# A change to a kernel

A Trainium2 kernel in raw Bass. Each change is traced through the code before it is run; then its result is given, and at the end why.

## The inputs

From the reference program:

~~~python
kernel_name = 'mk_rec_standalone_d1_rec_r8_fbc810'
_drawn_inputs = setup_inputs
def setup_inputs(seed: int=0):
    np.random.seed(seed)
    _w = jnp.asarray
    def _rec_inputs():
        import jax
        import jax.numpy as jnp
        _rk = jax.random.key(seed)
        r_target_key = -0.00154741 + 1.00114 * jax.random.normal(jax.random.fold_in(_rk, 1), (512, 64), jnp.float32)
        r_item_keys = -0.00010897 + 0.999902 * jax.random.normal(jax.random.fold_in(_rk, 2), (512, 200, 64), jnp.float32)
        r_item_values = 0.000157846 + 1.00013 * jax.random.normal(jax.random.fold_in(_rk, 3), (512, 200, 64), jnp.float32)
        r_mask = jax.random.randint(jax.random.fold_in(_rk, 4), (512, 200), 0, 2, jnp.int32)
        return (r_target_key, r_item_keys, r_item_values, r_mask)
    r_target_key, r_item_keys, r_item_values, r_mask = _rec_inputs()
    def _L0_rec_setup():
        import jax, jax.numpy as jnp
        import numpy as np
        B, L, D = (512, 200, 64)
        key = jax.random.key(seed)
        ks = jax.random.split(key, 7)
        target_key = jax.random.normal(ks[0], (B, D), dtype=jnp.float32)
        item_keys = jax.random.normal(ks[1], (B, L, D), dtype=jnp.float32)
        item_values = jax.random.normal(ks[2], (B, L, D), dtype=jnp.float32)
        mask = jax.random.randint(ks[3], (B, L), 0, 2, dtype=jnp.int32)
        scale = 1.0 / np.sqrt(D)
        W_target = jax.random.uniform(ks[4], (D, D), jnp.float32, -scale, scale)
        W_item = jax.random.uniform(ks[5], (D, D), jnp.float32, -scale, scale)
        W_value = jax.random.uniform(ks[6], (D, D), jnp.float32, -scale, scale)
        return {'target_key': target_key, 'item_keys': item_keys, 'item_values': item_values, 'mask': mask, 'W_target': W_target, 'W_item': W_item, 'W_value': W_value}
    _L0_rec_all = _L0_rec_setup()
    _L0_rec_in = {k: v for k, v in _L0_rec_all.items() if k in ('W_target', 'W_item', 'W_value')}
    del _L0_rec_all
    return {'r_target_key': r_target_key, 'r_item_keys': r_item_keys, 'r_item_values': r_item_values, 'r_mask': r_mask, 'L0_rec_W_target': _L0_rec_in['W_target'], 'L0_rec_W_item': _L0_rec_in['W_item'], 'L0_rec_W_value': _L0_rec_in['W_value']}
def setup_inputs(seed=0):
    import zlib
    import numpy as np
    out = dict(_drawn_inputs(seed))
    spreads = {}
    factors = {}
    for name, (base, spread) in spreads.items():
        noise = np.random.default_rng([zlib.crc32(name.encode()), seed]).standard_normal(out[name].shape)
        drawn = base * np.exp(spread * noise) if base else spread * noise
        out[name] = jnp.asarray(drawn.astype(out[name].dtype))
    for name, factor in factors.items():
        out[name] = (out[name] * factor).astype(out[name].dtype)
    return out
~~~

## The kernel

This version passes the check below.

~~~python
from contextlib import ExitStack
import concourse.bass as bass
from concourse import mybir
ALU = mybir.AluOpType
ACT = mybir.ActivationFunctionType
F32 = mybir.dt.float32
AX_X = mybir.AxisListType.X
P = 128
GRP = 4
GU = P // GRP
PAIRS = GU // 2
NT = 4
PAIRS_T = PAIRS // NT
FULL = 128
HALF = 64
EIGHTH = 8
HALVES = PAIRS // 2
HALVES_T = HALVES // NT
PITCH = GU + 2
PITCH_H = GU + 4
MASKED = 1.0e8
def masked_attention_kernel(nc, w_query, targets, w_value_cols, mask_rows, keys, values, out):
    B, D = out.shape
    L = mask_rows.shape[2]
    NBLK = B // P
    KB = L
    VB = 2 * D
    N_FULL = PAIRS_T * GRP
    N_HALF = HALVES_T * GRP
    KCOLS = N_FULL * KB
    VCOLS = (N_FULL + N_HALF + 1) * VB
    assert FULL + HALF + EIGHTH == L and 2 * D == P and B % P == 0
    CUT = N_FULL * VB
    out_blocks = out.rearrange("(n u) d -> n u d", u=P)
    with ExitStack() as ctx:
        def sb(name, shape, dt=F32):
            return ctx.enter_context(nc.sbuf_tensor(name, shape, dt))
        def psum(name, shape):
            return ctx.enter_context(nc.psum_tensor(name, shape, F32))
        def sem(name):
            return ctx.enter_context(nc.semaphore(name))
        key_ring = sb("key_ring", [P, NT, KCOLS])
        value_ring = sb("value_ring", [P, NT, VCOLS])
        w_query_sb = sb("w_query_sb", [D, 2, D])
        targets_sb = sb("targets_sb", [D, B])
        w_value_t = sb("w_value_t", [D, D])
        w_both = sb("w_both", [D, 2 * D])
        mask_sb = sb("mask_sb", [P, NBLK, L], mask_rows.dtype)
        mask_bias = sb("mask_bias", [P, NBLK, L])
        ident = sb("ident", [P, P])
        own_pair = sb("own_pair", [P, PAIRS, 2])
        pick = sb("pick", [P, 2, P])
        sta_query = sb("sta_query", [P, GRP, PAIRS, PITCH])
        sta_full = sb("sta_full", [P, GRP, PAIRS, PITCH])
        sta_half = sb("sta_half", [P, GRP, HALVES, PITCH_H])
        sta_eighth = sb("sta_eighth", [P, GRP, PAIRS, 2])
        biased = sb("biased", [P, L])
        neg_max = sb("neg_max", [P, 1])
        expd = sb("expd", [P, L])
        half_twice = sb("half_twice", [P, 2, HALF])
        eighth_again = sb("eighth_again", [P, PAIRS, EIGHTH])
        exp_sum = sb("exp_sum", [P, NBLK])
        inv_sum = sb("inv_sum", [P, NBLK])
        context = sb("context", [P, 2, D])
        context_t = sb("context_t", [D, P])
        result = sb("result", [P, NBLK, D])
        ps_query = psum("ps_query", [P, B])
        ps_scores = psum("ps_scores", [P, 512])
        ps_turn_full = psum("ps_turn_full", [P, 512])
        ps_turn_rest = psum("ps_turn_rest", [P, 512])
        ps_context = psum("ps_context", [P, 512])
        ps_small = psum("ps_small", [P, 512])
        ps_full_t = ps_turn_full[:, 0:P]
        ps_half_t = ps_turn_rest[:, 0:P]
        ps_eighth_t = ps_turn_rest[:, P:2 * P]
        ps_w_both = ps_small[0:D, 256:256 + 2 * D]
        ps_context_t = ps_small[0:D, 0:P]
        ps_project = ps_small[:, P:P + D]
        s_w_query = sem("s_w_query")
        s_targets = sem("s_targets")
        s_w_value = sem("s_w_value")
        s_mask = sem("s_mask")
        s_key = [sem(f"s_key{s}") for s in range(NT)]
        s_value = [sem(f"s_value{s}") for s in range(NT)]
        s_value_rest = sem("s_value_rest")
        s_key_used = sem("s_key_used")
        s_value_used = sem("s_value_used")
        s_fill = sem("s_fill")
        s_ident = sem("s_ident")
        s_pick = sem("s_pick")
        s_own = sem("s_own")
        s_query_zero = sem("s_query_zero")
        s_full_zero = sem("s_full_zero")
        s_half_zero = sem("s_half_zero")
        s_both = sem("s_both")
        s_both_copied = sem("s_both_copied")
        s_query = sem("s_query")
        s_sta_even = sem("s_sta_even")
        s_sta_odd = sem("s_sta_odd")
        s_mask_bias = sem("s_mask_bias")
        s_biased = sem("s_biased")
        s_neg_max = sem("s_neg_max")
        s_exp = sem("s_exp")
        s_half_twice = sem("s_half_twice")
        s_eighth_again = sem("s_eighth_again")
        s_inv_sum = sem("s_inv_sum")
        s_turn_full = sem("s_turn_full")
        s_turn_rest = sem("s_turn_rest")
        s_sta_full = sem("s_sta_full")
        s_sta_rest = sem("s_sta_rest")
        s_context = sem("s_context")
        s_context_t = sem("s_context_t")
        s_context_t_copied = sem("s_context_t_copied")
        s_project = sem("s_project")
        s_result = sem("s_result")
        s_stored = sem("s_stored")
        block = ctx.enter_context(nc.Block())
        @block.sync
        def _(sp):
            for n in range(NBLK):
                for s in range(NT):
                    if n > 0:
                        sp.wait_ge(s_key_used, NT * (n - 1) + s + 1)
                    sp.dma_start(key_ring[:, s, :], keys[n * NT + s]).then_inc(s_key[s], 16)
                for s in range(NT):
                    if n > 0:
                        sp.wait_ge(s_value_used, NT * (n - 1) + s + 1)
                    tile = values[n * NT + s]
                    if n == NBLK - 1 and s == NT - 1:
                        sp.dma_start(value_ring[:, s, 0:CUT], tile[:, 0:CUT]).then_inc(s_value[s], 16)
                        sp.dma_start(value_ring[:, s, CUT:], tile[:, CUT:]).then_inc(s_value_rest, 16)
                    else:
                        sp.dma_start(value_ring[:, s, :], tile).then_inc(s_value[s], 16)
        @block.gpsimd
        def _(pool):
            nc.gpsimd.memset(ident[:], 0.0).then_inc(s_fill, 1)
            pool.wait_ge(s_fill, 1)
            nc.gpsimd.affine_select(out=ident[:], in_=ident[:], compare_op=ALU.not_equal, fill=1.0, base=0,
                                    pattern=[[-1, P]], channel_multiplier=1).then_inc(s_ident, 1)
            nc.gpsimd.memset(own_pair[:], 1.0).then_inc(s_fill, 1)
            pool.wait_ge(s_fill, 2)
            nc.gpsimd.affine_select(out=own_pair[:], in_=own_pair[:], compare_op=ALU.is_ge, fill=0.0, base=0,
                                    pattern=[[-EIGHTH, PAIRS], [0, 2]], channel_multiplier=1).then_inc(s_fill, 1)
            pool.wait_ge(s_fill, 3)
            nc.gpsimd.affine_select(out=own_pair[:], in_=own_pair[:], compare_op=ALU.is_ge, fill=0.0,
                                    base=EIGHTH - 1, pattern=[[EIGHTH, PAIRS], [0, 2]],
                                    channel_multiplier=-1).then_inc(s_own, 1)
            nc.gpsimd.memset(sta_full[:], 0.0).then_inc(s_full_zero, 1)
            nc.gpsimd.memset(sta_half[:], 0.0).then_inc(s_half_zero, 1)
            nc.gpsimd.memset(pick[:], 0.0).then_inc(s_fill, 1)
            pool.wait_ge(s_fill, 4)
            for e in range(2):
                nc.gpsimd.affine_select(out=pick[:, e, e::2], in_=pick[:, e, e::2], compare_op=ALU.not_equal,
                                        fill=1.0, base=-e, pattern=[[-2, P // 2]],
                                        channel_multiplier=1).then_inc(s_pick, 1)
            for n in range(NBLK):
                pool.wait_ge(s_exp, n + 1)
                if n > 0:
                    pool.wait_ge(s_turn_rest, n)
                nc.gpsimd.tensor_copy(half_twice[:], expd[:, FULL:FULL + HALF].unsqueeze(1).to_broadcast([P, 2, HALF])) \
                    .then_inc(s_half_twice, 1)
        @block.scalar
        def _(act):
            act.dma_start(w_query_sb[:], w_query).then_inc(s_w_query, 16)
            act.dma_start(targets_sb[:], targets).then_inc(s_targets, 16)
            act.dma_start(mask_sb[:], mask_rows).then_inc(s_mask, 16)
            act.dma_start(w_value_t[:], w_value_cols).then_inc(s_w_value, 16)
            act.wait_ge(s_both, 1)
            nc.scalar.mul(w_both[:], ps_w_both, float(D) ** -0.5).then_inc(s_both_copied, 1)
            def place_odd_queries(n):
                if n == 0:
                    act.wait_ge(s_query_zero, 1)
                    act.wait_ge(s_query, 1)
                else:
                    act.wait_ge(s_query, 2)
                    act.wait_ge(s_key_used, NT * n)
                users = ps_query[D:P, n * P:(n + 1) * P].rearrange("p (g i e) -> p g i e", g=GRP, e=2)
                nc.scalar.copy(sta_query[D:P, :, :, 1], users[:, :, :, 1]).then_inc(s_sta_odd, 1)
            def exponentials(n):
                act.wait_ge(s_neg_max, n + 1)
                if n > 0:
                    act.wait_ge(s_turn_full, n)
                    act.wait_ge(s_half_twice, n)
                    act.wait_ge(s_eighth_again, n)
                nc.scalar.activation(expd[:], biased[:], ACT.Exp, bias=neg_max[:, 0:1], scale=1.0,
                                     accum_out=exp_sum[:, n:n + 1]).then_inc(s_exp, 1)
            def place_full(n):
                if n == 0:
                    act.wait_ge(s_full_zero, 1)
                act.wait_ge(s_turn_full, n + 1)
                nc.scalar.copy(sta_full[:, :, :, 0:2], ps_full_t.rearrange("p (g i e) -> p g i e", g=GRP, e=2)) \
                    .then_inc(s_sta_full, 1)
            def turn_context(n):
                act.wait_ge(s_context_t, n + 1)
                nc.scalar.copy(context_t[:], ps_context_t).then_inc(s_context_t_copied, 1)
            def finish(n):
                act.wait_ge(s_project, n + 1)
                act.wait_ge(s_inv_sum, n + 1)
                nc.scalar.activation(result[:, n, :], ps_project, ACT.Copy, scale=inv_sum[:, n:n + 1]) \
                    .then_inc(s_result, 1)
                act.wait_ge(s_result, n + 1)
                act.dma_start(out_blocks[n], result[:, n, :]).then_inc(s_stored, 16)
            place_odd_queries(0)
            for n in range(NBLK):
                if n > 0:
                    turn_context(n - 1)
                    finish(n - 1)
                exponentials(n)
                place_full(n)
                if n < NBLK - 1:
                    place_odd_queries(n + 1)
            turn_context(NBLK - 1)
            finish(NBLK - 1)
            act.wait_ge(s_stored, 16 * NBLK)
        @block.vector
        def _(dve):
            nc.vector.memset(sta_query[:], 0.0).then_inc(s_query_zero, 1)
            def place_even_queries(n):
                if n == 0:
                    dve.wait_ge(s_query_zero, 1)
                    dve.wait_ge(s_query, 1)
                else:
                    dve.wait_ge(s_query, 2)
                    dve.wait_ge(s_key_used, NT * n)
                users = ps_query[0:D, n * P:(n + 1) * P].rearrange("p (g i e) -> p g i e", g=GRP, e=2)
                nc.vector.tensor_copy(sta_query[0:D, :, :, 0], users[:, :, :, 0]).then_inc(s_sta_even, 1)
            def shift(n):
                dve.wait_ge(s_key_used, NT * (n + 1))
                if n == 0:
                    dve.wait_ge(s_mask_bias, 1)
                else:
                    dve.wait_ge(s_exp, n)
                nc.vector.tensor_tensor(biased[:], ps_scores[:, 0:L], mask_bias[:, n, :], ALU.add) \
                    .then_inc(s_biased, 1)
                dve.wait_ge(s_biased, n + 1)
                nc.vector.tensor_reduce(neg_max[:], biased[:], AX_X, ALU.max, negate=True).then_inc(s_neg_max, 1)
            def repeat_eighth(n):
                dve.wait_ge(s_exp, n + 1)
                if n > 0:
                    dve.wait_ge(s_turn_rest, n)
                nc.vector.tensor_copy(eighth_again[:],
                                      expd[:, FULL + HALF:L].unsqueeze(1).to_broadcast([P, PAIRS, EIGHTH])) \
                    .then_inc(s_eighth_again, 1)
            def place_rest(n):
                if n == 0:
                    dve.wait_ge(s_half_zero, 1)
                    dve.wait_ge(s_own, 1)
                dve.wait_ge(s_turn_rest, n + 1)
                halves = ps_half_t.rearrange("p (g h e) -> p g h e", g=GRP, e=4)
                nc.vector.tensor_copy(sta_half[0:HALF, :, :, 0:2], halves[0:HALF, :, :, 0:2]).then_inc(s_sta_rest, 1)
                nc.vector.tensor_copy(sta_half[HALF:P, :, :, 2:4], halves[HALF:P, :, :, 2:4]).then_inc(s_sta_rest, 1)
                nc.vector.tensor_tensor(
                    sta_eighth[:].rearrange("p g i e -> p g (i e)"), ps_eighth_t.rearrange("p (g m) -> p g m", g=GRP),
                    own_pair[:].rearrange("p i e -> p (i e)").unsqueeze(1).to_broadcast([P, GRP, GU]),
                    ALU.mult).then_inc(s_sta_rest, 1)
            def invert_sum(n):
                dve.wait_ge(s_exp, n + 1)
                nc.vector.reciprocal(inv_sum[:, n:n + 1], exp_sum[:, n:n + 1]).then_inc(s_inv_sum, 1)
            def take_context(n):
                dve.wait_ge(s_value_used, NT * (n + 1))
                if n > 0:
                    dve.wait_ge(s_context_t, n)
                nc.vector.tensor_copy(context[:], ps_context[:, 0:VB].rearrange("p (e d) -> p e d", e=2)) \
                    .then_inc(s_context, 1)
            place_even_queries(0)
            dve.wait_ge(s_mask, 16)
            nc.vector.tensor_scalar(mask_bias[:], mask_sb[:], -1.0, MASKED, ALU.add, ALU.mult).then_inc(s_mask_bias, 1)
            for n in range(NBLK):
                shift(n)
                repeat_eighth(n)
                place_rest(n)
                invert_sum(n)
                if n < NBLK - 1:
                    place_even_queries(n + 1)
                take_context(n)
        @block.tensor
        def _(pe):
            pe.wait_ge(s_w_query, 16)
            nc.tensor.matmul(ps_w_both, w_query_sb[:, 0, :],
                             w_query_sb[:, 1, :].unsqueeze(1).to_broadcast([D, 2, D]),
                             start=True, stop=True).then_inc(s_both, 1)
            pe.wait_ge(s_both_copied, 1)
            pe.wait_ge(s_targets, 16)
            nc.tensor.matmul(ps_query[:, 0:P], w_both[:], targets_sb[:, 0:P], start=True, stop=True) \
                .then_inc(s_query, 1)
            def window(sta, pitch, g, i):
                return sta[:, g].rearrange("p i c -> p (i c)")[:, i * GU:(i + 1) * GU]
            def score(n, s):
                pe.wait_ge(s_key[s], 16 * (n + 1))
                if s == 0:
                    pe.wait_ge(s_sta_even, n + 1)
                    pe.wait_ge(s_sta_odd, n + 1)
                    if n > 0:
                        pe.wait_ge(s_biased, n)
                for k in range(PAIRS_T):
                    for g in range(GRP):
                        c = (k * GRP + g) * KB
                        last = nc.tensor.matmul(
                            ps_scores[g * GU:(g + 1) * GU, 0:L], window(sta_query, PITCH, g, s * PAIRS_T + k),
                            key_ring[:, s, c:c + KB], start=s == 0 and k == 0,
                            stop=s == NT - 1 and k == PAIRS_T - 1)
                last.then_inc(s_key_used, 1)
            def turn_weights(n):
                if n == 0:
                    pe.wait_ge(s_ident, 1)
                pe.wait_ge(s_exp, n + 1)
                nc.tensor.transpose(ps_full_t, expd[:, 0:FULL], ident[:]).then_inc(s_turn_full, 1)
                if n > 0:
                    pe.wait_ge(s_sta_rest, 3 * n)
                pe.wait_ge(s_half_twice, n + 1)
                nc.tensor.transpose(ps_half_t, half_twice[:].rearrange("p r l -> p (r l)"), ident[:])
                pe.wait_ge(s_eighth_again, n + 1)
                nc.tensor.transpose(ps_eighth_t, eighth_again[:].rearrange("p r l -> p (r l)"), ident[:]) \
                    .then_inc(s_turn_rest, 1)
            def weigh(n, s):
                pe.wait_ge(s_value[s], 16 * (n + 1))
                if s == 0:
                    pe.wait_ge(s_sta_full, n + 1)
                    if n > 0:
                        pe.wait_ge(s_context, n)
                for k in range(PAIRS_T):
                    for g in range(GRP):
                        c = (k * GRP + g) * VB
                        nc.tensor.matmul(ps_context[g * GU:(g + 1) * GU, 0:VB],
                                         window(sta_full, PITCH, g, s * PAIRS_T + k), value_ring[:, s, c:c + VB],
                                         start=s == 0 and k == 0, stop=False)
                if s == 0:
                    pe.wait_ge(s_sta_rest, 3 * (n + 1))
                if n == NBLK - 1 and s == NT - 1:
                    pe.wait_ge(s_value_rest, 16)
                c = (N_FULL + N_HALF) * VB
                nc.tensor.matmul(ps_context[s * GU:(s + 1) * GU, 0:VB],
                                 sta_eighth[:, s].rearrange("p i e -> p (i e)"), value_ring[:, s, c:c + VB],
                                 start=False, stop=False)
                for k in range(HALVES_T):
                    for g in range(GRP):
                        c = (N_FULL + k * GRP + g) * VB
                        last = nc.tensor.matmul(
                            ps_context[g * GU:(g + 1) * GU, 0:VB], window(sta_half, PITCH_H, g, s * HALVES_T + k),
                            value_ring[:, s, c:c + VB], start=False, stop=s == NT - 1 and k == HALVES_T - 1)
                last.then_inc(s_value_used, 1)
            def pick_context(n):
                if n == 0:
                    pe.wait_ge(s_pick, 2)
                pe.wait_ge(s_context, n + 1)
                nc.tensor.matmul(ps_context_t, context[:, 0, :], pick[:, 0, :], start=True, stop=False)
                nc.tensor.matmul(ps_context_t, context[:, 1, :], pick[:, 1, :], start=False, stop=True) \
                    .then_inc(s_context_t, 1)
            def project(n):
                if n == 0:
                    pe.wait_ge(s_w_value, 16)
                else:
                    pe.wait_ge(s_result, n)
                pe.wait_ge(s_context_t_copied, n + 1)
                nc.tensor.matmul(ps_project, context_t[:], w_value_t[:], start=True, stop=True).then_inc(s_project, 1)
            for n in range(NBLK):
                for s in range(NT):
                    score(n, s)
                    if n == 0 and s == 0:
                        nc.tensor.matmul(ps_query[:, P:B], w_both[:], targets_sb[:, P:B], start=True, stop=True) \
                            .then_inc(s_query, 1)
                    if n > 0 and s == 0:
                        pick_context(n - 1)
                    if n > 0 and s == 1:
                        project(n - 1)
                turn_weights(n)
                for s in range(NT):
                    weigh(n, s)
            pick_context(NBLK - 1)
            project(NBLK - 1)
def kernel(**inputs):
    import numpy as np
    import concourse.bacc as bacc
    from concourse.bass_utils import run_bass_kernel_spmd
    target, mask = np.asarray(inputs["r_target_key"]), np.asarray(inputs["r_mask"])
    B, L = mask.shape
    D = target.shape[1]
    NBLK = B // P
    tiles = NBLK * NT
    k = np.asarray(inputs["r_item_keys"]).reshape(NBLK, GRP, NT, PAIRS_T, 2, L, D)
    k = k.transpose(0, 2, 4, 6, 3, 1, 5).reshape(tiles, P, PAIRS_T * GRP * L)
    v = np.asarray(inputs["r_item_values"]).reshape(NBLK, GRP, PAIRS, 2, L, D)
    full = v[..., 0:FULL, :].reshape(NBLK, GRP, NT, PAIRS_T, 2, FULL, D)
    full = full.transpose(0, 2, 5, 3, 1, 4, 6).reshape(tiles, P, PAIRS_T * GRP * 2 * D)
    half = v[..., FULL:FULL + HALF, :].reshape(NBLK, GRP, NT, HALVES_T, 2, 2, HALF, D)
    half = half.transpose(0, 2, 4, 6, 3, 1, 5, 7).reshape(tiles, P, HALVES_T * GRP * 2 * D)
    eighth = v[..., FULL + HALF:L, :].transpose(0, 1, 2, 4, 3, 5).reshape(tiles, P, 2 * D)
    arrays = {
        "w_query": np.stack([inputs["L0_rec_W_target"], inputs["L0_rec_W_item"]], axis=1),
        "targets": target.T,
        "w_value_cols": np.asarray(inputs["L0_rec_W_value"]).T,
        "mask_rows": mask.reshape(NBLK, P, L).transpose(1, 0, 2),
        "keys": k,
        "values": np.concatenate([full, half, eighth], axis=2),
    }
    arrays = {name: np.ascontiguousarray(a) for name, a in arrays.items()}
    nc = bacc.Bacc("TRN2", target_bir_lowering=False, num_devices=1)
    args = [nc.dram_tensor(name, a.shape, mybir.dt.from_np(a.dtype), kind="ExternalInput").ap()
            for name, a in arrays.items()]
    out = nc.dram_tensor("out", target.shape, F32, kind="ExternalOutput").ap()
    masked_attention_kernel(nc, *args, out)
    r = run_bass_kernel_spmd(nc, [arrays], core_ids=[0])
    return r.results[0]["out"]
~~~

## The check

Each version is built for the chip and then run in the instruction-level simulator with its race detector on. The run must end, and the outputs must be finite and agree with the reference within bounds. A version can fail by a data race, a semaphore race, a deadlock, NaN or inf, wrong values, a read of memory that it has not written, or a refusal by the build. The simulator fills memory that was never written with NaN and refuses most reads of bytes that still belong to an earlier tile.

## Change 1, to the kernel above

~~~diff
--- before.py
+++ after.py
@@ -19,6 +19,7 @@
 PITCH = GU + 2
 PITCH_H = GU + 4
 MASKED = 1.0e8
+CHAINS = 2
 def masked_attention_kernel(nc, w_query, targets, w_value_cols, mask_rows, keys, values, out):
     B, D = out.shape
     L = mask_rows.shape[2]
@@ -27,7 +28,8 @@
     VB = 2 * D
     N_FULL = PAIRS_T * GRP
     N_HALF = HALVES_T * GRP
-    KCOLS = N_FULL * KB
+    DT = D // NT
+    KCOLS = DT * KB
     VCOLS = (N_FULL + N_HALF + 1) * VB
     assert FULL + HALF + EIGHTH == L and 2 * D == P and B % P == 0
     CUT = N_FULL * VB
@@ -44,16 +46,17 @@
         w_query_sb = sb("w_query_sb", [D, 2, D])
         targets_sb = sb("targets_sb", [D, B])
         w_value_t = sb("w_value_t", [D, D])
-        w_both = sb("w_both", [D, 2 * D])
+        w_both = sb("w_both", [D, D])
         mask_sb = sb("mask_sb", [P, NBLK, L], mask_rows.dtype)
         mask_bias = sb("mask_bias", [P, NBLK, L])
         ident = sb("ident", [P, P])
         own_pair = sb("own_pair", [P, PAIRS, 2])
         pick = sb("pick", [P, 2, P])
-        sta_query = sb("sta_query", [P, GRP, PAIRS, PITCH])
+        query = sb("query", [P, NBLK, D])
         sta_full = sb("sta_full", [P, GRP, PAIRS, PITCH])
         sta_half = sb("sta_half", [P, GRP, HALVES, PITCH_H])
         sta_eighth = sb("sta_eighth", [P, GRP, PAIRS, 2])
+        half_biased = sb("half_biased", [P, L])
         biased = sb("biased", [P, L])
         neg_max = sb("neg_max", [P, 1])
         expd = sb("expd", [P, L])
@@ -64,8 +67,8 @@
         context = sb("context", [P, 2, D])
         context_t = sb("context_t", [D, P])
         result = sb("result", [P, NBLK, D])
-        ps_query = psum("ps_query", [P, B])
-        ps_scores = psum("ps_scores", [P, 512])
+        ps_query = psum("ps_query", [P, NBLK, D])
+        ps_chain = [psum(f"ps_chain{c}", [P, 512]) for c in range(CHAINS)]
         ps_turn_full = psum("ps_turn_full", [P, 512])
         ps_turn_rest = psum("ps_turn_rest", [P, 512])
         ps_context = psum("ps_context", [P, 512])
@@ -73,7 +76,7 @@
         ps_full_t = ps_turn_full[:, 0:P]
         ps_half_t = ps_turn_rest[:, 0:P]
         ps_eighth_t = ps_turn_rest[:, P:2 * P]
-        ps_w_both = ps_small[0:D, 256:256 + 2 * D]
+        ps_w_both = ps_small[0:D, 256:256 + D]
         ps_context_t = ps_small[0:D, 0:P]
         ps_project = ps_small[:, P:P + D]
         s_w_query = sem("s_w_query")
@@ -83,20 +86,19 @@
         s_key = [sem(f"s_key{s}") for s in range(NT)]
         s_value = [sem(f"s_value{s}") for s in range(NT)]
         s_value_rest = sem("s_value_rest")
-        s_key_used = sem("s_key_used")
         s_value_used = sem("s_value_used")
         s_fill = sem("s_fill")
         s_ident = sem("s_ident")
         s_pick = sem("s_pick")
         s_own = sem("s_own")
-        s_query_zero = sem("s_query_zero")
         s_full_zero = sem("s_full_zero")
         s_half_zero = sem("s_half_zero")
         s_both = sem("s_both")
         s_both_copied = sem("s_both_copied")
         s_query = sem("s_query")
-        s_sta_even = sem("s_sta_even")
-        s_sta_odd = sem("s_sta_odd")
+        s_query_copied = sem("s_query_copied")
+        s_term = sem("s_term")
+        s_half_biased = sem("s_half_biased")
         s_mask_bias = sem("s_mask_bias")
         s_biased = sem("s_biased")
         s_neg_max = sem("s_neg_max")
@@ -120,7 +122,7 @@
             for n in range(NBLK):
                 for s in range(NT):
                     if n > 0:
-                        sp.wait_ge(s_key_used, NT * (n - 1) + s + 1)
+                        sp.wait_ge(s_term, D * (n - 1) + (s + 1) * DT)
                     sp.dma_start(key_ring[:, s, :], keys[n * NT + s]).then_inc(s_key[s], 16)
                 for s in range(NT):
                     if n > 0:
@@ -167,15 +169,10 @@
             act.dma_start(w_value_t[:], w_value_cols).then_inc(s_w_value, 16)
             act.wait_ge(s_both, 1)
             nc.scalar.mul(w_both[:], ps_w_both, float(D) ** -0.5).then_inc(s_both_copied, 1)
-            def place_odd_queries(n):
-                if n == 0:
-                    act.wait_ge(s_query_zero, 1)
-                    act.wait_ge(s_query, 1)
-                else:
-                    act.wait_ge(s_query, 2)
-                    act.wait_ge(s_key_used, NT * n)
-                users = ps_query[D:P, n * P:(n + 1) * P].rearrange("p (g i e) -> p g i e", g=GRP, e=2)
-                nc.scalar.copy(sta_query[D:P, :, :, 1], users[:, :, :, 1]).then_inc(s_sta_odd, 1)
+            for n in range(2):
+                act.wait_ge(s_query, n + 1)
+                blocks = slice(n, n + 1 if n == 0 else NBLK)
+                nc.scalar.copy(query[:, blocks, :], ps_query[:, blocks, :]).then_inc(s_query_copied, 1)
             def exponentials(n):
                 act.wait_ge(s_neg_max, n + 1)
                 if n > 0:
@@ -200,38 +197,43 @@
                     .then_inc(s_result, 1)
                 act.wait_ge(s_result, n + 1)
                 act.dma_start(out_blocks[n], result[:, n, :]).then_inc(s_stored, 16)
-            place_odd_queries(0)
-            for n in range(NBLK):
+            for n in range(NBLK):
+                exponentials(n)
+                place_full(n)
                 if n > 0:
                     turn_context(n - 1)
                     finish(n - 1)
-                exponentials(n)
-                place_full(n)
-                if n < NBLK - 1:
-                    place_odd_queries(n + 1)
             turn_context(NBLK - 1)
             finish(NBLK - 1)
             act.wait_ge(s_stored, 16 * NBLK)
         @block.vector
         def _(dve):
-            nc.vector.memset(sta_query[:], 0.0).then_inc(s_query_zero, 1)
-            def place_even_queries(n):
-                if n == 0:
-                    dve.wait_ge(s_query_zero, 1)
-                    dve.wait_ge(s_query, 1)
-                else:
-                    dve.wait_ge(s_query, 2)
-                    dve.wait_ge(s_key_used, NT * n)
-                users = ps_query[0:D, n * P:(n + 1) * P].rearrange("p (g i e) -> p g i e", g=GRP, e=2)
-                nc.vector.tensor_copy(sta_query[0:D, :, :, 0], users[:, :, :, 0]).then_inc(s_sta_even, 1)
+            def add_terms(n, s):
+                dve.wait_ge(s_key[s], 16 * (n + 1))
+                if s == 0:
+                    dve.wait_ge(s_query_copied, 1 if n == 0 else 2)
+                for j in range(DT):
+                    d = s * DT + j
+                    chain = ps_chain[d % CHAINS][:, 0:L]
+                    items, scale = key_ring[:, s, j * L:(j + 1) * L], query[:, n, d:d + 1]
+                    if d < CHAINS:
+                        if n > 0:
+                            dve.wait_ge(s_half_biased if d == 0 else s_biased, n)
+                        last = nc.vector.tensor_scalar(chain, items, scale, None, ALU.mult)
+                    else:
+                        dve.wait_ge(s_term, n * D + d - CHAINS + 1)
+                        last = nc.vector.scalar_tensor_tensor(chain, items, scale, chain, ALU.mult, ALU.add)
+                    last.then_inc(s_term, 1)
             def shift(n):
-                dve.wait_ge(s_key_used, NT * (n + 1))
+                dve.wait_ge(s_term, D * (n + 1))
                 if n == 0:
                     dve.wait_ge(s_mask_bias, 1)
                 else:
                     dve.wait_ge(s_exp, n)
-                nc.vector.tensor_tensor(biased[:], ps_scores[:, 0:L], mask_bias[:, n, :], ALU.add) \
-                    .then_inc(s_biased, 1)
+                nc.vector.tensor_tensor(half_biased[:], ps_chain[0][:, 0:L], mask_bias[:, n, :], ALU.add) \
+                    .then_inc(s_half_biased, 1)
+                dve.wait_ge(s_half_biased, n + 1)
+                nc.vector.tensor_tensor(biased[:], ps_chain[1][:, 0:L], half_biased[:], ALU.add).then_inc(s_biased, 1)
                 dve.wait_ge(s_biased, n + 1)
                 nc.vector.tensor_reduce(neg_max[:], biased[:], AX_X, ALU.max, negate=True).then_inc(s_neg_max, 1)
             def repeat_eighth(n):
@@ -262,44 +264,33 @@
                     dve.wait_ge(s_context_t, n)
                 nc.vector.tensor_copy(context[:], ps_context[:, 0:VB].rearrange("p (e d) -> p e d", e=2)) \
                     .then_inc(s_context, 1)
-            place_even_queries(0)
             dve.wait_ge(s_mask, 16)
             nc.vector.tensor_scalar(mask_bias[:], mask_sb[:], -1.0, MASKED, ALU.add, ALU.mult).then_inc(s_mask_bias, 1)
             for n in range(NBLK):
+                for s in range(NT):
+                    add_terms(n, s)
                 shift(n)
                 repeat_eighth(n)
                 place_rest(n)
                 invert_sum(n)
-                if n < NBLK - 1:
-                    place_even_queries(n + 1)
-                take_context(n)
+                if n > 0:
+                    take_context(n - 1)
+            take_context(NBLK - 1)
         @block.tensor
         def _(pe):
             pe.wait_ge(s_w_query, 16)
-            nc.tensor.matmul(ps_w_both, w_query_sb[:, 0, :],
-                             w_query_sb[:, 1, :].unsqueeze(1).to_broadcast([D, 2, D]),
-                             start=True, stop=True).then_inc(s_both, 1)
+            nc.tensor.matmul(ps_w_both, w_query_sb[:, 0, :], w_query_sb[:, 1, :], start=True, stop=True) \
+                .then_inc(s_both, 1)
             pe.wait_ge(s_both_copied, 1)
             pe.wait_ge(s_targets, 16)
-            nc.tensor.matmul(ps_query[:, 0:P], w_both[:], targets_sb[:, 0:P], start=True, stop=True) \
-                .then_inc(s_query, 1)
+            nc.tensor.matmul(ps_query[:, 0], targets_sb[:, 0:P], w_both[:], start=True, stop=True).then_inc(s_query, 1)
+            pe.wait_ge(s_query_copied, 1)
+            for n in range(1, NBLK):
+                last = nc.tensor.matmul(ps_query[:, n], targets_sb[:, n * P:(n + 1) * P], w_both[:],
+                                        start=True, stop=True)
+            last.then_inc(s_query, 1)
             def window(sta, pitch, g, i):
                 return sta[:, g].rearrange("p i c -> p (i c)")[:, i * GU:(i + 1) * GU]
-            def score(n, s):
-                pe.wait_ge(s_key[s], 16 * (n + 1))
-                if s == 0:
-                    pe.wait_ge(s_sta_even, n + 1)
-                    pe.wait_ge(s_sta_odd, n + 1)
-                    if n > 0:
-                        pe.wait_ge(s_biased, n)
-                for k in range(PAIRS_T):
-                    for g in range(GRP):
-                        c = (k * GRP + g) * KB
-                        last = nc.tensor.matmul(
-                            ps_scores[g * GU:(g + 1) * GU, 0:L], window(sta_query, PITCH, g, s * PAIRS_T + k),
-                            key_ring[:, s, c:c + KB], start=s == 0 and k == 0,
-                            stop=s == NT - 1 and k == PAIRS_T - 1)
-                last.then_inc(s_key_used, 1)
             def turn_weights(n):
                 if n == 0:
                     pe.wait_ge(s_ident, 1)
@@ -342,6 +333,8 @@
             def pick_context(n):
                 if n == 0:
                     pe.wait_ge(s_pick, 2)
+                else:
+                    pe.wait_ge(s_result, n)
                 pe.wait_ge(s_context, n + 1)
                 nc.tensor.matmul(ps_context_t, context[:, 0, :], pick[:, 0, :], start=True, stop=False)
                 nc.tensor.matmul(ps_context_t, context[:, 1, :], pick[:, 1, :], start=False, stop=True) \
@@ -354,18 +347,13 @@
                 pe.wait_ge(s_context_t_copied, n + 1)
                 nc.tensor.matmul(ps_project, context_t[:], w_value_t[:], start=True, stop=True).then_inc(s_project, 1)
             for n in range(NBLK):
+                turn_weights(n)
                 for s in range(NT):
-                    score(n, s)
-                    if n == 0 and s == 0:
-                        nc.tensor.matmul(ps_query[:, P:B], w_both[:], targets_sb[:, P:B], start=True, stop=True) \
-                            .then_inc(s_query, 1)
+                    weigh(n, s)
                     if n > 0 and s == 0:
                         pick_context(n - 1)
                     if n > 0 and s == 1:
                         project(n - 1)
-                turn_weights(n)
-                for s in range(NT):
-                    weigh(n, s)
             pick_context(NBLK - 1)
             project(NBLK - 1)
 def kernel(**inputs):
@@ -377,8 +365,8 @@
     D = target.shape[1]
     NBLK = B // P
     tiles = NBLK * NT
-    k = np.asarray(inputs["r_item_keys"]).reshape(NBLK, GRP, NT, PAIRS_T, 2, L, D)
-    k = k.transpose(0, 2, 4, 6, 3, 1, 5).reshape(tiles, P, PAIRS_T * GRP * L)
+    k = np.asarray(inputs["r_item_keys"]).reshape(NBLK, P, L, NT, D // NT)
+    k = k.transpose(0, 3, 1, 4, 2).reshape(tiles, P, D // NT * L)
     v = np.asarray(inputs["r_item_values"]).reshape(NBLK, GRP, PAIRS, 2, L, D)
     full = v[..., 0:FULL, :].reshape(NBLK, GRP, NT, PAIRS_T, 2, FULL, D)
     full = full.transpose(0, 2, 5, 3, 1, 4, 6).reshape(tiles, P, PAIRS_T * GRP * 2 * D)
~~~

### Trace

1. The diff, in order.
- Constants: `CHAINS = 2`, `DT = D // NT` = 16, `KCOLS = DT * KB` = 3200 (before: 16·200 = 3200).
- Buffers: `w_both` becomes [64,64]; `sta_query` goes; `query` [128,4,64] and `half_biased` [128,200] arrive.
- PSUM: `ps_query` becomes [128,4,64], `ps_scores` becomes two `ps_chain`, and `ps_w_both` narrows.
- Semaphores: `s_key_used`, `s_query_zero`, `s_sta_even` and `s_sta_odd` go; `s_query_copied`, `s_term` and `s_half_biased` arrive.
- SP waits on `s_term`. ACT copies queries, and `turn_context`/`finish` move behind `place_full`.
- DVE gains `add_terms` and a two-part `shift`, and `take_context` lags one block.
- PE loses `score`, makes queries user-major, and delays `pick_context`/`project`, with a new `s_result` wait.
- Host: keys are laid out d-major.

2. Host layout. The reshape (4,128,200,4,16) with transpose (0,3,1,4,2) gives (block, s, user, j, item). Row `n * NT + s`, columns `j*L:(j+1)*L`, hold component d = 16s+j of all 200 items for user p. `query[:, n, d:d + 1]` has the same d: s=0,j=0 gives 0, s=2,j=5 gives 37, s=3,j=15 gives 63. The old score row g·32+2i+e is the natural user number, so mask, expd and output keep their meaning.

3. Query values. `ps_w_both` = W_targetᵀ·W_item, scaled by 1/8. The matmul of `targets_sb[:, 0:P]` (K=64, M=128) with `w_both` (N=64) gives target·W_targetᵀ·W_item, the former vector with users on partitions. Each matmul is a complete group with its own start flag; a later start clears bits only, so earlier query data stays.

4. Query ordering. PE writes block 0 and `s_query` is 1; ACT copies slice 0:1 and `s_query_copied` is 1; PE waits on 1, writes blocks 1..3, and the last makes `s_query` 2; ACT copies 1:4. DVE waits on 1 for n=0 and on 2 afterwards. PE matmuls complete in order, as the Trainium skill's TensorE page states, so the last increment covers all three blocks. Every `query` column is written before its read.

5. Could chain updates read stale sums? For n=0, d=0 and d=1 are plain multiplies that initialise both chains. d=2 waits on `s_term >= 1`, so term 0 on chain 0 is complete. d=37 waits on 36, covering term 35. d=63 waits on 62. For n=1, d=2 waits on 65. Increments all come from one strict FIFO engine, so these counts name particular terms. `shift` waits on 64(n+1) before reading either chain.

6. Chain reuse. At n=1, d=0 waits on `s_half_biased >= 1`, after the last read of chain 0; d=1 waits on `s_biased >= 1`, after chain 1 and `half_biased` are read. The next `half_biased` write is behind that same wait. `biased` and `neg_max` are rewritten after `s_exp >= n`, and that activation itself followed `s_neg_max`. All three buffers close.

7. Operand legality. `scalar_tensor_tensor` takes SBUF items, an SBUF [P,1] scalar and one PSUM tensor, and writes fp32 to PSUM. The VectorE limit is one PSUM tensor input, which is kept. Input and output chain have identical addresses and fp32 elements, with no shifted overlap. Each `shift` add also has just one PSUM input. The `tensor_scalar` with `None` has one operation. Start quadrants all agree.

8. Key ring. For n=1 slot 0, SP waits on `s_term >= 16`: terms 0..15 have read it. Slot 3 waits on 64. For n=3 slot 3 the value is 128+64 = 192. `s_key[s]` rises 16 per block and cannot receive the next 16 until DVE has passed the preceding wait.

9. Does moving ACT's context work expose `sta_full` to an early overwrite? `place_full(n)` waits on `s_turn_full >= n + 1`. That transpose follows `weigh(n-1, 3)` on PE, and PE completion is in order, so the old stationary reads are over. `place_rest(n)` waits on `s_turn_rest >= n + 1`, with the same closure for `sta_half` and `sta_eighth`. Before the transpose rewrites `ps_turn_full`, PE has already met `s_sta_full >= n` in `weigh(n-1, 0)`; `ps_turn_rest` is guarded by `3 * n`.

10. Delayed context. In DVE iteration 1, `place_rest(1)` needs `turn_weights(1)`, which PE issues before `weigh(1,0)`. DVE then does `take_context(0)` on `s_value_used >= 4`; PE's `weigh(1,0)` waits on `s_context >= 1` before restarting the bank. In iteration 2 `take_context(1)` waits on `s_context_t >= 1`, supplied by `pick_context(0)` after `weigh(1,0)`. Finally `take_context(3)` waits on 16 used tiles and `s_context_t >= 3`, supplied inside iteration 3. No cycle there.

11. Could ACT and PE lock? ACT at n=1 runs exp 1, full 1, then turn 0 and finish 0. PE runs turn 1, weigh(1,0), pick 0, weigh(1,1), project 0. Project needs ACT's turn 0; finish needs project 0 and `s_inv_sum >= 1`, already given. ACT reaches exp 2 afterwards, and PE asks for `s_exp >= 3` only after its fourth weigh. In the tail `pick_context(3)` waits on `s_result >= 3`, given by finish(2) in ACT iteration 3. SP's values for block 1 wait on weigh(0,*), which needs no key of block 2. All queues advance.

12. `ps_small` bank. `finish(n-1)` may now be late, so `pick_context(n)` could write beside its read of `ps_project`. The added `pe.wait_ge(s_result, n)` closes that. `project(n)` waits for the copy of `ps_context_t`, and `pick_context(0)` follows `s_both_copied`. `context_t` is overwritten only after `finish(n-1)` passed `s_project >= n`.

13. PSUM layout. Seven banks suffice if each tensor has its own: query, two chains, two turns, context, small. `ps_query` is now 1024 bytes rather than 2048. Were `ps_chain0` packed behind it in the same bank, DVE's first terms could meet PE's query blocks 1..3, since both go on after `s_query_copied >= 1`. Whether `psum_tensor` rounds to a bank is not in the printed lines, and the Trainium skill does not say. This stays an open risk, not a finding.

14. Numerics and space. Bias is 0 or -1e8; adding it to chain 0 first leaves unmasked sums intact, and masked exponentials are zero either way. SBUF growth (1024+800 bytes) is below the 8704 removed.

15. Forecast: every traced order and value holds. The riskiest new access is `place_full(n)` over `sta_full`, closed by `act.wait_ge(s_turn_full, n + 1)` with PE's in-order completion. The remaining doubt is the half-bank `ps_query`. A pass is expected.

Verdict before the run: it passes the check (chance of passing: 80 in 100).

### Result

The version passed the check. It also gave the right result on a Trainium2 chip.

## Why change 1 passed

A near version deadlocked:

~~~text
DeadlockException: Deadlock detected!
simulate(): machine quiescent with 8 timeline(s) still parked — deadlock:
  Core 0: ACT waits for PE, PE waits for ACT.
  Core 0: ACT is stuck at I-160 (TensorCopy, kernel.py:192): s_context_t (Sem138) is 0 and must be >= 1. PE I-982 (Matmult, kernel.py:338) would add 1, but comes 32 instructions after I-944, where PE is stuck; 3 more instructions would add to it.
  Core 0: PE is stuck at I-944 (Matmult, kernel.py:298): s_exp (Sem129) is 1 and must be >= 2. ACT I-170 (Activation, kernel.py:182) would add 1, but comes 6 instructions after I-160, where ACT is stuck; 2 more instructions would add to it.
[cut]
~~~

From that version to this one:

~~~diff
--- before.py
+++ after.py
@@ -199,9 +199,9 @@
                 act.dma_start(out_blocks[n], result[:, n, :]).then_inc(s_stored, 16)
             for n in range(NBLK):
+                exponentials(n)
+                place_full(n)
                 if n > 0:
                     turn_context(n - 1)
                     finish(n - 1)
-                exponentials(n)
-                place_full(n)
             turn_context(NBLK - 1)
             finish(NBLK - 1)
@@ -334,4 +334,6 @@
                 if n == 0:
                     pe.wait_ge(s_pick, 2)
+                else:
+                    pe.wait_ge(s_result, n)
                 pe.wait_ge(s_context, n + 1)
                 nc.tensor.matmul(ps_context_t, context[:, 0, :], pick[:, 0, :], start=True, stop=False)
~~~

The change moves `pick_context(n - 1)` on PE behind `turn_weights(n)` and `weigh(n, 0)`. `turn_weights(n)` waits on `s_exp >= n + 1`, so ACT must issue `exponentials(n)` before it waits in `turn_context(n - 1)` for `s_context_t >= n`. The passing ACT loop does this: `exponentials(n)` and `place_full(n)` come first. `place_full(1)` needs only `s_turn_full >= 2`, which PE gives once `s_exp` is 2; `weigh(1, 0)` then finds `s_sta_full >= 2`, and `pick_context(0)` follows.

The near version had `turn_context(n - 1)` and `finish(n - 1)` first. Its message names both sides: ACT stuck at I-160 with `s_context_t` 0, needing 1; PE stuck at I-944 with `s_exp` 1, needing 2. Each increment stands behind the other engine's wait: I-982 on PE, I-170 on ACT. That is block 1. The rule comes from the code and message: each queue takes its instructions in order.

The new order lets `finish(NBLK - 2)` still read `ps_project` when PE reaches the tail's `pick_context(NBLK - 1)`, which writes the same bank, `ps_small`. `pe.wait_ge(s_result, n)` orders them, as the PSUM page's bank rule requires. For `n` of 1 and 2 the order already holds: `pick_context(n)` follows `turn_weights(n + 1)`, which waits on `s_exp >= n + 2`, and ACT issues `exponentials(n + 1)` only after `finish(n - 1)` has passed `act.wait_ge(s_result, n)`. The near version's run says nothing about this line; leaving it out is not run.

The trace in hindsight. Step 11 decided it: it runs ACT as "exp 1, full 1, then turn 0 and finish 0" against PE's turn 1, weigh(1,0), pick 0, and finds no cycle. Step 12 closes the `ps_small` bank with the added `s_result` wait, but states the hazard too widely: of the `pick_context` calls only the tail's, `pick_context(3)`, needs that wait. The counts hold: terms 16, 64 and 192, 16 used tiles.

Step 11 is also right about SP: the values of block 1 wait on `s_value_used` 1 to 4, and `weigh(0, *)` needs nothing that SP issues behind them, such as the keys of block 2. The keys of block 1 are issued before those values and are guarded by `s_term` 16 to 64.

Step 13's doubt about two tensors in one bank rested on the unprinted `psum_tensor` allocator. The pass shows no reported conflict in this layout; it does not show the allocator's rule.

To carry over. When a change delays one engine's production of a result behind a wait on a second engine, check that the second engine issues what that wait needs before it waits for the delayed result, and recheck the bank reuse which the new order exposes.
